# A change to a kernel

A Trainium2 kernel in raw Bass. Each change is traced through the code before it is run; then its result is given, and at the end why.

## The inputs

The reference program's inputs, by name, type and shape:

~~~text
x: float32 [32, 64, 1024]
itok_B_0_15: int32 [32]
itok_B_0_2: int32 [32]
itok_B_3_7: int32 [32]
L0_cond_weights: float32 [16, 64, 64]
L1_cond_weights: float32 [16, 64, 64]
L2_cond_W: float32 [1024, 1024]
L2_cond_lora_A: float32 [5, 1024, 32]
L2_cond_lora_B_w: float32 [1024, 32]
L3_cond_weight: float32 [8, 1024, 1024]
~~~

## The kernel

This version passes the check below. Parts that the changes do not touch are left out, as marked.

~~~python
# ... lines 1 to 4 stand in the diff
from concourse import mybir
F32 = mybir.dt.float32
F32R = mybir.dt.float32r
I32 = mybir.dt.int32
ALU = mybir.AluOpType
ACT = mybir.ActivationFunctionType
AX = mybir.AxisListType
P = 128
B, T, D = 32, 64, 1024
NC_, NL, R, NA = 16, 5, 32, 8
KT = D // P
PAIRS = B // 2
CH = 4
# ... lines 18 to 24 stand in the diff
LOOK = 2
RAW = 4
SEL = 4
RING = 12
# ... lines 29 to 34 stand in the diff
PLACE_A, PLACE_B, NEXT_A = (17, 2), (19, 2), (21, 2)
NEXT_B = PLACE_A
MORE = (23, 1)
# ... lines 38 to 44 left out
C_SIZE = C_SLOT + 3
# ... lines 46 to 57 left out
def build(nc, xt, indices, w0t, w1, wt, lora_a, lora_b, w3t, plan_c, eye_c, out):
    at = [1152]
    def sb(name, shape, dtype, offset=None):
        size = 4 * int(np.prod(shape[1:]))
        if offset is None:
            offset = at[0]
            at[0] += (size + 31) // 32 * 32
        return nc.alloc_sbuf_tensor_at(name, shape, dtype, offset=offset)
    xT = sb("xT", [P, KT, B * T], F32)
    aT_at = at[0]
    aT = sb("aT", [P, 2, KT, CT], F32R)
    ring_at = at[0]
    ring = sb("ring", [P, RING * UNIT], F32R)
    raw = sb("raw", [P, RAW, D], F32)
    stage_at = at[0]
    stage = sb("stage", [P, 2, D], F32)
    st_at = at[0]
    st = sb("st", [P, 2, 2, P], F32R)
    eye = sb("eye", [P, P + T], F32)
# ... lines 77 to 83 stand in the diff
    mix_tab = stage[:, 0, :]
    w1_s, w0_s = stage[:, 1, 0:D // 2], stage[:, 1, D // 2:D]
    by_parity = lambda ap: ap.rearrange("p g (c e n) -> p g c e n", e=2, n=T)
    mix_tab_of = lambda rows, e: by_parity(mix_tab[rows, :].rearrange("p (g n) -> p g n", g=2))[:, :, :, e, :]
# ... lines 88 to 94 stand in the diff
    assert b_at + 4 * 3 * CT <= ring_at
    tiles_of = lambda half: slice(HALF, KT) if half == 1 else slice(0, HALF)
    cols_of = lambda half: slice(D // 2, D) if half == 1 else slice(0, D // 2)
    chunk = lambda c: slice(CT * c, CT * (c + 1))
    four = lambda ap: ap.rearrange("p (k n) -> p k n", k=HALF)
# ... lines 100 to 107 stand in the diff
    both_of = lambda q: ring[:, 2 * UNIT * q:2 * UNIT * (q + 1)].rearrange("p (t k n) -> p t k n", t=2, k=HALF)
    kw = four(raw[:, 0:2, :].rearrange("p a n -> p (a n)"))
# ... lines 110 to 126 stand in the diff
    END_COLS = (slice(0, 512), slice(512, 768), slice(768, D))
    def end_acc(p, part):
        return (acc(p)[:, 0, :], acc(p)[:, 1, 0:256], acc(1 - p)[:, 1, 256:512])[part]
# ... lines 130 to 134 left out
    events = []
    low_events = lambda c: [("low", c, n) for n in range(CP)]
    events += [("P1", 0, o) for o in range(HALF)] + [("P1", 1, 0), ("P1", 1, 1)] + low_events(0)
# ... lines 138 to 154 stand in the diff
        if name not in sem:
            sem[name] = nc.alloc_semaphore(name)
        return sem[name]
    def wait_l2(eng, event):
        eng.wait_ge(s("l2"), at_event[event])
# ... lines 160 to 177 left out
    def get(word, field):
        return (word >> field[0]) & (2 ** field[1] - 1)
# ... lines 180 to 188 left out
    def end_slot(eng, n_slots):
        more = eng.snap(n_slots & (SURE - 1))
        m = within(eng, more + ENDS, ENDS, SLOTS - 1)
        half = within(eng, ((more + 1) >> 1) + ENDS // 2, ENDS // 2, (SLOTS - 1) // 2)
# ... lines 193 to 196 left out
    def out_part(row, part, rows=slice(0, T)):
        return out[bass.ds(row, 1), rows, END_COLS[part]].rearrange("a t d -> (a t) d")
    with nc.Block() as block:
        @block.sync
        def _(sp):
            block_of = lambda src, a, half: src[a:a + 1, 2 - half:3 - half].rearrange("a b k p n -> p (a b k) n")
            x_block = lambda half, c: block_of(xt, c, half)
# ... lines 204 to 210 stand in the diff
                    wait_l2(sp, w_last[w_before(w)])
                sp.dma_start(raw_of(w_slot(w)), w_block(out_half, in_half)).then_inc(s(f"w_in{w}"), 16)
            def load_stg(half, c):
                sp.dma_start(stg, x_block(half, c)).then_inc(s("stg"), 16)
            def load_kw(src):
                sp.dma_start(kw, src).then_inc(s("kw"), 16)
# ... lines 217 to 227 left out
            sp.dma_start(a_raw, lora_a).then_inc(s("stg"), 16)
            load_x(2, 2, 0)
            sp.dma_start(b_raw, lora_b).then_inc(s("kw"), 16)
# ... lines 231 to 265 stand in the diff
                e = sp.value_load(plan[0:1, bass.ds(n + ADAPTER, 1)], min_val=0, max_val=NA - 1)
                for t in range(t0, t0 + HALF):
                    sp.wait_ge(s("w_lo"), n * KT + (t + WBASE - RAW + 1))
                    src = w3t[bass.ds(e, 1), t * P:(t + 1) * P, :].rearrange("a p (q n) -> p (a q) n", q=2)
                    sp.dma_start(adapter_raw(t), src).then_inc(s(f"raw{t % RAW}"), 16)
            def first_adapters(k, t0):
# ... lines 272 to 278 stand in the diff
                    sp.dma_start(adapter_raw(t), src).then_inc(s(f"raw{t % RAW}"), 16)
            def store(p, word, name, summed=False):
                rows, single = batches(word), get(word, SINGLE)
# ... lines 282 to 345 left out
        def _(pool):
# ... lines 347 to 377 left out
            def mixers_last(word):
                cs = [pool.value_load(toks[0:1, 0, bass.ds(b, 1)], min_val=0, max_val=NC_ - 1) for b in batches(word)]
# ... lines 380 to 382 left out
                with pool.If(get(word, SINGLE) < 1):
# ... lines 384 to 387 left out
                    whole(slice(T, P), cs[1], slice(T, P)).then_inc(s("end_st"), 1)
                with pool.Else():
                    whole(slice(0, P), cs[0], slice(0, T)).then_inc(s("end_st"), 3)
            def w_eyes(dst, name):
                for k in range(HALF):
                    v = dst[:, k, P * k:P * (k + 1)]
# ... lines 394 to 401 stand in the diff
            pool.wait_ge(s("plan"), 1)
            pool.memset(last_mix[:, :], 0.0).then_inc(s("zeroed"), 1)
# ... lines 404 to 433 left out
        def _(act):
# ... lines 435 to 439 left out
            as_f32 = lambda ap: ap.bitcast(F32)
            def w_hi(w, src, ks=slice(0, HALF)):
                act.activation(hi_of(w_slot(w))[:, ks, :], src[:, ks, :], ACT.Copy).then_inc(s("w_hi"), ks.stop - ks.start)
            def x_hi(n, src, ks=slice(0, HALF)):
# ... lines 444 to 449 left out
            def x_loaded(n):
                act.wait_ge(s(f"x_in{n}"), 16)
                for ks in halves:
                    x_hi(n, raw_of(x_slot(n)), ks)
# ... lines 454 to 464 stand in the diff
                    l = act.value_load(toks[0:1, 1, b:b + 1], min_val=0, max_val=NL - 1)
                    act.activation(a_sel[:, pair % SEL, :, h, :, :].rearrange("p k t r -> p k (t r)"),
                                   as_f32(a_tab[:, bass.ds(l, 1), :, :, :].rearrange("p l k t r -> p (l k) (t r)")),
                                   ACT.Copy).then_inc(s("a_sel"), 1)
# ... lines 469 to 471 left out
            def low_cols(c):
                wait_l2(act, ("low", c, CP - 1))
                act.activation(low[:, :].rearrange("p (j n) -> p j n", n=P), low_parts_of(1), ACT.Copy).then_inc(s("low_cols"), 1)
            def low_highs(c):
# ... lines 476 to 482 stand in the diff
            def copy_out(event, phase, j, dst, name, os=range(HALF)):
                for o in os:
                    wait_l2(act, (event, j, o))
                    act.activation(dst[:, o, :], ps_l2(phase, j, o), ACT.Copy).then_inc(s(name), 1)
            t1 = lambda j, os=range(HALF): copy_out("P1", 0, j, out_block(2, j), "t1", os)
# ... lines 488 to 502 stand in the diff
                    wait_l2(act, w_last[w_before(w)])
                for ks in halves:
                    w_hi(w, raw_of(w_slot(w)) if src is None else src, ks)
            first_two, last_two = (0, 1), (2, 3)
# ... lines 507 to 523 left out
            for e in range(2):
                rows = slice(T * e, T * (e + 1))
                act.activation(mix_tab_of(rows, e), by_parity(ps_low[rows, :, :])[:, :, :, e, :], ACT.Copy).then_inc(s("mix_tab"), 1)
            act.wait_ge(s("kw"), 16)
            act.activation(b_split[:, :], b_raw, ACT.Copy, scale=0.5).then_inc(s("b_split"), 1)
            w_loaded(1)
            t1(0)
# ... lines 531 to 536 stand in the diff
            t1(1, first_two)
            for pair in range(4, 7):
# ... lines 539 to 548 left out
            c11(1, first_two)
            seed(0, last_two)
# ... lines 551 to 587 stand in the diff
                act.activation(dst, adapter_raw(t), ACT.Copy).then_inc(s("w_hi"), 1)
            wait_l2(act, ("C22", 1, 1))
# ... lines 590 to 603 left out
            def mixed_cols(p, word):
                single = get(word, SINGLE)
                with act.If(single < 1):
                    for h in range(2):
                        own, other = slice(h * T, (h + 1) * T), slice((1 - h) * T, (2 - h) * T)
# ... lines 609 to 695 left out
        def _(dve):
            as_f32 = lambda ap: ap.bitcast(F32)
            dve.wait_ge(s("x_in0_0"), 16)
            dve.tensor_copy(hi_of(x_slot(0))[:, 0, :], raw_of(x_slot(0))[:, 0, :]).then_inc(s("x_hi"), 1)
# ... lines 700 to 716 left out
            def x_lo(n, src=None, ks=slice(0, HALF)):
# ... lines 718 to 723 left out
            def w_los(w, src):
                for ks in halves:
                    w_lo(w, src, ks)
            def x_los(n, src=None):
                for ks in halves:
                    x_lo(n, src, ks)
            def t3(j):
                dve.wait_ge(s("keep"), 16 * (j + 1))
                dve.wait_ge(s("stg"), in_stg(f"B12_{j}"))
                dve.tensor_tensor(keep, keep, stg, ALU.subtract).then_inc(s("T3"), 1)
            def t2(j):
                dve.wait_ge(s("T3"), j + 1)
# ... lines 736 to 758 stand in the diff
                dve.wait_ge(s("kw"), 32)
                dve.tensor_tensor(kw, kw, w1t, ALU.add).then_inc(s("S2"), 1)
                dve.wait_ge(s("S2"), 1)
                dve.tensor_tensor(kw, kw, w2t, ALU.subtract).then_inc(s("S2"), 1)
            def s3():
# ... lines 764 to 779 stand in the diff
                    wait_l2(dve, (event, j, o))
                    dve.tensor_tensor(dst[:, o, :], ps_l2(phase, j, o), src[:, o, :], ALU.add).then_inc(s(name), 1)
            c22 = lambda j: add_out("C22", 2, j, out_block(2, j + 2), out_block(2, j + 2), "c22")
            c12 = lambda j: add_out("C12", 2, j, out_block(1, j + 2), out_block(1, j + 2), "c12")
# ... lines 784 to 793 left out
            def low_parts(c):
                low_sum(c)
                low_lows(c)
            def plan_steps():
                used, done = [C_SIZE], [0]
# ... lines 799 to 805 stand in the diff
                    dve.wait_ge(s("chain"), done[0])
                    done[0] += 1
                def tt(dst, a, b, op):
                    after()
                    dve.tensor_tensor(dst, a, b, op).then_inc(s("chain"), 1)
# ... lines 811 to 822 left out
                def turned(dst, src):
                    after()
                    dve.transpose(dst, src).then_inc(s("chain"), 1)
                def rows(ap, n):
                    return ap.unsqueeze(1).to_broadcast([B, n, ap.shape[1]])
                def cols(ap, m):
                    return ap.unsqueeze(2).to_broadcast([B, ap.shape[1], m])
# ... lines 830 to 836 stand in the diff
                total(a_own, row)
                cnt, half, occurs, key = cell(NA), cell(NA), cell(NA), cell(NA)
# ... lines 839 to 850 left out
                first, order, last = cell(NA), cell(NA), cell(NA)
# ... lines 852 to 938 left out
            def take(n=None):
                for _ in itertools.islice(making, n):
                    pass
# ... lines 942 to 945 left out
                dve.tensor_tensor(d, d, eye[:, 0:P], ALU.add).then_inc(s("A11"), 1)
# ... lines 947 to 967 left out
            for b, l in enumerate(loras):
                dve.tensor_copy(a_sel[:, b // 2, :, b % 2, :, :].rearrange("p k t r -> p k (t r)"),
                                as_f32(a_tab[:, bass.ds(l, 1), :, :, :].rearrange("p l k t r -> p (l k) (t r)")))\
                   .then_inc(s("a_sel0"), 1)
# ... lines 972 to 977 stand in the diff
            for n, (v, src) in enumerate(((b_split, b_raw), (b_diff, b_less))):
                if n:
                    dve.wait_ge(s("b_split"), 3)
# ... lines 981 to 986 stand in the diff
            x_los(3)
            s3()
# ... lines 989 to 993 left out
            x_los(5, keep)
            w_los(3, w2t)
# ... lines 996 to 1026 stand in the diff
                for t in range(*tiles):
                    dve.wait_ge(s("w_hi"), n * KT + (WBASE + t + 1))
                    dve.tensor_tensor(in_two(unit_of(t, 1)), adapter_raw(t), as_f32(in_two(unit_of(t, 0))), ALU.subtract)\
                       .then_inc(s("w_lo"), 1)
# ... lines 1031 to 1037 left out
            def rows_lo(p, r_hi):
                for h in range(2):
                    own, other = slice(h * T, (h + 1) * T), slice((1 - h) * T, (2 - h) * T)
# ... lines 1041 to 1083 left out
            for i in range(ENDS):
                earlier, word = step(i, earlier, word)
                if i == LOOK:
                    m, half, _, ahead = end_slot(dve, n_slots)
# ... lines 1088 to 1098 left out
        def _(pe):
            ones = lambda cols: nc.const_aps.tensor(1.0, [P, cols], mybir.dt.bfloat16)
            def warm(n, dst):
                for i in range(n):
# ... lines 1103 to 1111 stand in the diff
                for k in ks:
                    if whole_wait:
                        pe.wait_ge(s("w_lo"), HALF * w + (k // 2 + 1) * 2)
                        pe.wait_ge(s("x_lo"), HALF * n + (k // 2 + 1) * 2)
                    cs = slice(P * o, P * (o + 1))
                    pe.matmul(dst, hi_of(qw)[:, k, cs], hi_of(qx)[:, k, :], start=start and k == 0, stop=False, skip_group_check=True)
                    pe.matmul(dst, hi_of(qw)[:, k, cs], lo_of(qx)[:, k, :], start=False, stop=False, skip_group_check=True)
                    last = pe.matmul(dst, lo_of(qw)[:, k, cs], hi_of(qx)[:, k, :], start=False, stop=stop and k == HALF - 1,
                                     skip_group_check=True)
                return last
            def product(w, n, phase, j, start, stop, ready, os=range(HALF)):
                for o in os:
                    if start:
                        place_free(phase, j, o)
                    else:
                        pe.wait_ge(s(ready), HALF * j + o + 1)
                    main(w, n, ps_l2(phase, j, o), o, start, stop).then_inc(s("l2"), 1)
            def low_rank(c, upper, lower):
                if c:
                    pe.wait_ge(s("low_sum"), c)
                else:
                    pe.wait_ge(s("mix_tab"), 2)
                pe.wait_ge(s("x_lo"), HALF * (max(upper, lower) + 1))
                for j in range(CP):
                    pair = CP * c + j
                    pe.wait_ge(s("a_sel" if c else "a_sel0"), 2 * (pair + 1 - (CP if c else 0)))
                    for k in range(KT):
                        x = both_of(x_slot(upper if k >= HALF else lower))
                        last = pe.matmul(ps_low[:, j // 2, 2 * P * (j % 2):2 * P * (j % 2 + 1)],
                                         a_sel[:, pair % SEL, k, :, :, :].rearrange("p h t r -> p (h t r)"),
                                         x[:, :, k % HALF, P * j:P * (j + 1)], start=(k == 0), stop=(k == KT - 1))
                    last.then_inc(s("l2"), 1)
            def low_ready(c):
                pe.wait_ge(s("low_lo"), 2 * (c + 1))
# ... lines 1146 to 1151 stand in the diff
                return delta(b_split, D // 2 + P * o, j, ps_l2(phase, j, o)).then_inc(s("l2"), 1)
            def delta2(j, phase, o, stop=True):
                return delta(b_split, P * o, j, ps_l2(phase, j, o), stop).then_inc(s("l2"), 1)
            w, x = (hi_of(w_slot(0)), lo_of(w_slot(0))), (hi_of(x_slot(0)), lo_of(x_slot(0)))
            for k in range(HALF):
                for a, b in ((0, 0), (0, 1), (1, 0)):
# ... lines 1158 to 1168 left out
                    for o in (1, 2, 3, 0) if high and k == 0 else range(HALF):
                        if high and k == 0 and o == 0:
                            pe.wait_ge(s("w_hi"), 1)
                        last = pe.matmul(ps_l2(0, 0, o), w[a][:, k, P * o:P * (o + 1)], x[b][:, k, :],
# ... lines 1173 to 1176 left out
            for c in range(0, NC_ // 2, 2):
                two = slice(T * c, T * (c + 2))
                for g in range(2):
                    rows = slice(g * T, (g + 1) * T)
                    last = pe.matmul(ps_low[:, g, two], w0_s[rows, two], w1_s[rows, two], start=True, stop=True)
            last.then_inc(s("mm"), 2)
            product(0, 1, 0, 1, True, True, None, (0, 1))
            for j in range(2):
# ... lines 1185 to 1190 left out
                            low_ready(j)
                        delta1(j, 0, o - 1)
                delta1(j, 0, HALF - 1)
# ... lines 1194 to 1211 stand in the diff
                low_ready(2 + j)
                delta2(j, 2, 0)
                main(*p5, False, False, (2, 3))
                for o in range(1, HALF):
# ... lines 1216 to 1222 stand in the diff
            def slot_record(i):
                return record(slot_word(pe, i))
            def record(word):
                return (pe.snap(get(word, THIS) * KT), [ring_place(pe, word, f) for f in (PLACE_A, PLACE_B)],
                        get(word, SINGLE))
            def products(i, mine, passes, tiles):
                count8, offs, _ = mine
                for k in range(*tiles):
# ... lines 1231 to 1234 left out
                    for j, (start, part) in enumerate(passes):
# ... lines 1236 to 1238 left out
                        for n in range(2):
                            last = pe.matmul(acc(i)[:, n, :], x3_split(i, k, start, P),
# ... lines 1241 to 1397 left out
~~~

## The check

Each version is built for the chip and then run in the instruction-level simulator with its race detector on. The run must end, and the outputs must be finite and agree with the reference within bounds. A version can fail by a data race, a semaphore race, a deadlock, NaN or inf, wrong values, a read of memory that it has not written, or a refusal by the build. The simulator fills memory that was never written with NaN and refuses most reads of bytes that still belong to an earlier tile. The race detector takes semaphore waits and drains, with what follows from them, as order. Queue order serves between TensorE's matmuls and transposes, except in the row-tile case below; on another engine it does not order a compute instruction's write after an earlier compute instruction's read, whatever the distance. It also counts as data races, when nothing orders them, two engines on one PSUM bank and 32-partition quadrant, reads included; two matmuls from different row tiles of one tiling mode into one bank and quadrant; and two Pool instructions in which different Q7 cores both read or both write the same 16 partitions, the cores being counted from each operand's start partition. A wait on an engine's compute instruction covers its earlier compute instructions. Most reads of SBUF or PSUM bytes last written under another tensor's name are refused, padding included.

## Change 1, to the kernel above

~~~diff
--- before.py
+++ after.py
@@ -1,4 +1,5 @@
 import contextlib
+import functools
 import itertools
 import numpy as np
 import concourse.bass as bass
@@ -18,7 +19,7 @@
 CT = B * T // CH
 CB = B // CH
 CP = PAIRS // CH
-ITEMS, OPERANDS = 16, 7
+OPERANDS = 6
 SLOTS = B // 2 + NA // 2
 SURE = B // 2
 ENDS = SURE - 1
@@ -29,6 +30,7 @@
 UNIT = 2 * D
 HALF = KT // 2
 WARM = 18
+CELLS = 616
 BATCH0, BATCH1, SINGLE = (0, 5), (5, 5), (10, 1)
 LOAD_A, LOAD_B = (11, 1), (12, 1)
 THIS = (13, 4)
@@ -77,7 +79,8 @@
     plan = sb("plan", [1, HEAD + SLOTS], I32)
     toks = sb("toks", [1, 3, B], I32)
     cells_at = at[0]
-    cells = sb("cells", [B, 800], F32)
+    cells = sb("cells", [B, CELLS], F32)
+    leaf_b = sb("leaf_b", [P, 2 * P], F32R)
     last_mix = sb("last_mix", [P, P], F32, offset=cells_at)
     last_row = raw[:, 0, :]
     asked = sb("asked", [B, B], I32)
@@ -88,7 +91,9 @@
     b_split = sb("b_split", [P, D], F32R, offset=stage_at + 4 * D)
     low = sb("low", [P, CT], F32, offset=st_at)
     a_tab = sb("a_tab", [P, NL, KT, 2, R], F32R, offset=aT_at)
-    a_sel = sb("a_sel", [P, SEL, KT, 2, 2, R], F32R, offset=aT_at + 4 * NL * KT * 2 * R)
+    sel_at = aT_at + 4 * NL * KT * 2 * R
+    a_sel = sb("a_sel", [P, SEL, KT, 2, 2, R], F32R, offset=sel_at)
+    leaf_sel = sb("leaf_sel", [P, 6, 2, 2 * P], F32R, offset=sel_at)
     b_at = aT_at + 4 * (NL * KT * 2 * R + SEL * KT * 4 * R)
     b_diff = sb("b_diff", [P, CT], F32R, offset=b_at)
     low_split = sb("low_split", [P, 2, CT], F32R, offset=b_at + 4 * CT)
@@ -100,8 +105,8 @@
     ring_f = sb("ring_f", [P, RING * UNIT], F32, offset=ring_at)
     def out_block(half, c):
         return xT[:, tiles_of(half), chunk(c)]
-    w_slot = lambda w: (1, 0, 2, 1, 0, 2, 1)[w]
-    x_slot = lambda n: 3 + n % 3
+    w_slot = lambda w: (1, 0, 2, 1, 2, 1)[w]
+    x_slot = lambda n: (3, 4, 5, 3, 4, 5, 3, 4, 5, 4, 3, 4, 5, 3)[n]
     hi_of = lambda q: four(ring[:, 2 * UNIT * q:2 * UNIT * q + UNIT])
     lo_of = lambda q: four(ring[:, 2 * UNIT * q + UNIT:2 * UNIT * (q + 1)])
     raw_of = lambda q: four(ring_f[:, 2 * UNIT * q + UNIT:2 * UNIT * (q + 1)])
@@ -110,17 +115,55 @@
     stg = four(raw[:, 2:4, :].rearrange("p a n -> p (a n)"))
     b_raw = raw[:, 0, :]
     b_less = raw[:, 1, 0:CT]
+    leaf_b_raw = raw[:, 1, CT:CT + 2 * P]
     a_raw = raw[:, 2:4, :].rearrange("p a n -> p (a n)")[:, 0:NL * KT * R]
     w1t, w2t, keep, b11 = out_block(2, 2), out_block(2, 3), out_block(1, 3), out_block(1, 2)
+    later = w2t
+    t4_of = lambda j: out_block(2, j)
+    x8_raw = raw_of(1)
+    a22 = raw_of(0)
+    quarter = lambda o, i: a22[:, 2 * (i - 1):2 * i, 2 * P * (o - 1):2 * P * o]
+    as_leaf_w = lambda ap: ap.rearrange("p (k n) -> p k n", k=2)
+    first_unit = [as_leaf_w(ring[:, D // 2 * n:D // 2 * (n + 1)]) for n in range(4)]
+    a22_r = four(ring[:, UNIT:2 * UNIT])
+    quarter_r = lambda o, i: a22_r[:, 2 * (i - 1):2 * i, 2 * P * (o - 1):2 * P * o]
+    LEAF_RAW = {"A11": (1, 1), "A12": (1, 2), "A21": (2, 1), "A22": (2, 2),
+                "S1": (2, 2), "S2": (2, 2), "S3": (2, 1), "S4": (1, 2)}
+    leaf_w_raw = lambda name: quarter(*LEAF_RAW[name])
+    sel_part = lambda n: leaf_sel[:, n, :, :]
+    leaf_w = {"A11": (sel_part(0), quarter_r(1, 1)), "S1": (sel_part(1), sel_part(2)), "A12": (sel_part(3), sel_part(4)),
+              "S2": (sel_part(5), quarter_r(2, 2)), "S3": (first_unit[2], quarter_r(2, 1)),
+              "S4": (first_unit[3], quarter_r(1, 2)), "A22": (first_unit[0], first_unit[1])}
+    block4 = lambda i, j: t4_of(j - 1)[:, 2 * (i - 1):2 * i, :]
+    leaf_x_raw = {"B11": block4(1, 1), "T1": block4(1, 1), "T3": block4(1, 2), "B21": block4(2, 1), "T4": block4(2, 1),
+                  "B22": block4(2, 2), "T2": block4(2, 2)}
+    LEAF_UNITS = {"B11": 10, "T1": 11, "B21": 6, "T3": 7, "T2": 8, "B22": 9, "T4": 2}
+    x_parts = lambda u: [ring[:, UNIT * u + D * n:UNIT * u + D * (n + 1)].rearrange("p (k n) -> p k n", k=2) for n in range(2)]
+    leaf_x = {name: x_parts(u) for name, u in LEAF_UNITS.items()}
+    LEAF = (("L1", "A11", "B11"), ("L5", "S1", "T1"), ("L2", "A12", "B21"), ("L6", "S2", "T2"), ("L3", "S4", "B22"),
+            ("L7", "S3", "T3"), ("L4", "A22", "T4"))
+    nth = lambda order, name: order.index(name) + 1
+    in_w_hi = functools.partial(nth, ("A22", "A12", "A11", "S1", "S3", "S2", "S4"))
+    in_x_hi = functools.partial(nth, ("B11", "T1", "B21", "T3", "B22", "T2", "T4"))
+    in_leaf_w = functools.partial(nth, ("lo A22", "S1", "lo S1", "S3", "S2", "lo A12", "S4", "lo A11", "lo S3", "lo S2", "lo S4"))
+    in_leaf_x = functools.partial(nth, ("lo B11", "T1", "lo T1", "T3", "lo B21", "lo T3", "lo B22", "T2", "lo T2", "T4", "lo T4"))
     def unit(g, part):
         return ring[:, g * UNIT + part * D:g * UNIT + (part + 1) * D]
     ps = [nc.alloc_psum_tensor(f"ps{i}", [P, 2, 512], F32) for i in range(4)]
     ps_low = ps[2]
     l2_banks = [ps[i][:, j, :] for i in (0, 1, 3) for j in range(2)]
     NB = len(l2_banks)
-    FINAL = ("c11", "c21", "c12")
+    LEAF_AT = 4 * HALF
     def ps_l2(phase, j, o):
         return l2_banks[(HALF * (2 * phase + j) + o) % NB]
+    ps_x, ps_y, ps_z = ([l2_banks[(LEAF_AT + 2 * n + o) % NB] for o in range(2)] for n in range(3))
+    def bank_free(n):
+        for name, first, count in (("c11", 0, KT), ("u3", KT, KT), ("R11", LEAF_AT, 2), ("R21", LEAF_AT + 2, 2),
+                                   ("R12", LEAF_AT + 4, 2), ("c12", LEAF_AT + NB, KT)):
+            if first <= n - NB < first + count:
+                return s(name), n - NB - first + 1
+    def nth_bank(phase, j, o):
+        return HALF * (2 * phase + j) + o + (NB if phase == 2 else 0)
     def acc(i):
         return ps[(1, 3)[i % 2]]
     mixed_ps = [ps[0], ps[2]]
@@ -138,17 +181,19 @@
     events += [("C11", 0, o) for o in range(HALF)] + [("P1", 1, 2), ("P1", 1, 3)] + low_events(1)
     events += [("C11", 1, o) for o in range(HALF)]
     for j in range(2):
-        events += [(name, j, o) for name in ("P6", "P7", "C21") for o in range(HALF)]
+        events += [(name, j, o) for name in ("P6", "P7") for o in range(HALF)]
+    events += [(name, 0, o) for name, _, _ in LEAF for o in range(2)]
     for j in range(2):
         events += low_events(2 + j)
         events += [(name, j, o) for name in ("C22", "C12") for o in range(HALF)]
     at_event = {e: n + 1 for n, e in enumerate(events)}
-    x_last = [("low", 0, 3), ("low", 1, 3), ("C11", 0, 3), ("C11", 1, 3), ("P6", 0, 3), ("P7", 0, 3), ("C21", 0, 3),
-              ("P6", 1, 3), ("P7", 1, 3), ("C21", 1, 3), ("C22", 0, 1), ("low", 2, 3), ("C12", 0, 3),
-              ("C22", 1, 1), ("low", 3, 3), ("C12", 1, 3)]
-    w_last = [("P1", 1, 3), ("C11", 1, 3), ("P6", 1, 3), ("P7", 1, 3), ("C21", 1, 3), ("C22", 1, 1), ("C12", 1, 3)]
+    x_last = [("low", 0, 3), ("low", 1, 3), ("C11", 0, 3), ("C11", 1, 3), ("P6", 0, 3), ("P7", 0, 3), ("P6", 1, 3), ("P7", 1, 3),
+              ("C22", 0, 1), ("low", 2, 3), ("C12", 0, 3), ("C22", 1, 1), ("low", 3, 3), ("C12", 1, 3)]
+    x_before = lambda n: {8: ("L5", 0, 1), 9: ("L3", 0, 1), 10: ("L7", 0, 1), 11: x_last[9], 12: x_last[8],
+                          13: x_last[10]}.get(n) or x_last[n - 3]
+    w_last = [("P1", 1, 3), ("C11", 1, 3), ("P6", 1, 3), ("P7", 1, 3), ("C22", 1, 1), ("C12", 1, 3)]
     w_before = lambda w: max(v for v in range(w) if w_slot(v) == w_slot(w))
-    IN_STG = ("a", "B12_0", "B12_1", "B11_1", "B11_0 again", "B22_0", "B11_1 again", "B22_1")
+    IN_STG = ("a", "B12_0", "B12_1", "B11_0 again", "B22_0", "B11_1 again", "B22_1")
     in_stg = lambda name: 16 * (IN_STG.index(name) + 1)
     sem = {}
     def s(name):
@@ -204,7 +249,7 @@
             w_block = lambda out_half, in_half: block_of(wt, 2 - out_half, in_half)
             def load_x(n, half, c):
                 if n >= 3:
-                    wait_l2(sp, x_last[n - 3])
+                    wait_l2(sp, x_before(n))
                 sp.dma_start(raw_of(x_slot(n)), x_block(half, c)).then_inc(s(f"x_in{n}"), 16)
             def load_w(w, out_half, in_half):
                 if w >= 3:
@@ -231,35 +276,45 @@
             load_w(1, 1, 2)
             sp.dma_start(w1t, w_block(2, 1)).then_inc(s("w1t"), 16)
             sp.dma_start(w2t, w_block(1, 1)).then_inc(s("w2t"), 16)
+            def load_later(half, c):
+                sp.dma_start(later, x_block(half, c)).then_inc(s("later"), 16)
             sp.wait_ge(s("b_split"), 4)
+            sp.wait_ge(s("leaf_b"), 3)
             load_kw(w_block(2, 2))
             load_x(3, 2, 1)
             load_keep(2)
             sp.wait_ge(s("a_tab"), 2)
             load_stg(1, 2)
             sp.dma_start(b11, x_block(1, 0)).then_inc(s("b11"), 16)
-            load_w(4, 2, 2)
-            load_x(6, 2, 0)
+            wait_l2(sp, ("C11", 1, 3))
+            sp.dma_start(a22, w_block(2, 2)).then_inc(s("a22"), 16)
+            sp.wait_ge(s("seed"), HALF)
+            sp.dma_start(t4_of(0), x_block(2, 0)).then_inc(s("B21_0"), 16)
             sp.wait_ge(s("x_lo"), HALF * 6)
             load_keep(3)
+            sp.wait_ge(s("w_lo"), HALF * 4)
+            load_later(1, 1)
             sp.wait_ge(s("T4"), 1)
             load_stg(1, 3)
-            sp.wait_ge(s("T3"), 2)
-            load_stg(1, 1)
-            load_x(9, 2, 1)
+            sp.wait_ge(s("T2"), 2)
+            load_later(2, 1)
+            sp.wait_ge(s("x_lo"), HALF * 7)
             sp.wait_ge(s("T4"), 2)
             load_stg(1, 0)
-            load_w(5, 1, 1)
-            load_x(10, 1, 2)
-            load_x(11, 1, 2)
+            load_w(4, 1, 1)
+            wait_l2(sp, w_last[3])
+            sp.dma_start(x8_raw, x_block(1, 2)).then_inc(s("x_in8"), 16)
+            load_x(9, 1, 2)
             sp.wait_ge(s("T1"), 1)
             load_stg(2, 2)
-            load_w(6, 1, 2)
+            sp.wait_ge(s("x_lo"), HALF * 9)
+            wait_l2(sp, ("L4", 0, 1))
+            load_w(5, 1, 2)
             sp.wait_ge(s("S4"), 1)
             load_kw(x_block(1, 3))
-            sp.wait_ge(s("x_lo"), HALF * 13)
+            sp.wait_ge(s("x_lo"), HALF * 11)
             load_stg(1, 1)
-            load_x(14, 1, 3)
+            load_x(12, 1, 3)
             sp.wait_ge(s("T1"), 2)
             load_stg(2, 3)
             def load_adapter(n, t0):
@@ -272,7 +327,7 @@
                 e = head(sp, ADAPTER + k, 0, NA - 1)
                 for t in range(t0, t0 + HALF):
                     if k == 0 and t < RAW:
-                        sp.wait_ge(s("x_lo"), HALF * (14 if t < 2 else 16))
+                        sp.wait_ge(s("x_lo"), HALF * (12 if t < 2 else 14))
                     else:
                         sp.wait_ge(s("w_lo"), KT * k + t + WBASE - RAW + 1)
                     src = w3t[bass.ds(e, 1), t * P:(t + 1) * P, :].rearrange("a p (q n) -> p (a q) n", q=2)
@@ -394,8 +449,8 @@
                     pool.tensor_tensor(v, v, eye[:, 0:P], ALU.add).then_inc(s(name), 1)
             pool.wait_ge(s("S3"), 1)
             w_eyes(w2t, "S3")
-            pool.wait_ge(s("w_in4"), 16)
-            w_eyes(raw_of(w_slot(4)), "A22")
+            pool.wait_ge(s("a22"), 16)
+            w_eyes(a22, "A22")
             pool.wait_ge(s("low_lo"), 2 * CH)
             pool.wait_ge(s("low_hi"), 5 * CH)
             pool.memset(st[:, :, :, :].bitcast(F32), 0.0).then_inc(s("zeroed"), 1)
@@ -454,11 +509,13 @@
             def x_from(n, src, name, value):
                 act.wait_ge(s(name), value)
                 if src is not None:
-                    wait_l2(act, x_last[n - 3])
+                    wait_l2(act, x_before(n))
                 for ks in halves:
                     x_hi(n, raw_of(x_slot(n)) if src is None else src, ks)
-            def select(pair):
-                if pair >= SEL:
+            def select(pair, leaf=None):
+                if leaf:
+                    wait_l2(act, leaf)
+                elif pair >= SEL:
                     wait_l2(act, ("low", (pair - SEL) // CP, (pair - SEL) % CP))
                 for h in range(2):
                     b = 2 * pair + h
@@ -476,7 +533,7 @@
                 j = c % 2
                 act.wait_ge(s("low_sum"), c + 1)
                 if c >= 2:
-                    wait_l2(act, ("C21", j, HALF - 1))
+                    wait_l2(act, ("L4" if j == 0 else "L3", 0, 1))
                 for h, src, dst, n in ((0, 0, 0, 2), (1, 2, 2, 1), (1, 2, 0, 2), (0, 0, 3, 1), (1, 2, 3, 1)):
                     act.activation(of_batch(low_split[R * dst:R * (dst + n), j, :], h),
                                    of_batch(low[R * src:R * (src + n), :], h), ACT.Copy).then_inc(s("low_hi"), 1)
@@ -488,15 +545,32 @@
             c11 = lambda j, os=range(HALF): copy_out("C11", 0, j, out_block(1, j), "c11", os)
             u2 = lambda j, os=range(HALF): copy_out("P6", 1, j, out_block(1, j + 2), "u2", os)
             u3 = lambda j, os=range(HALF): copy_out("P7", 1, j, out_block(2, j + 2), "u3", os)
-            def c21(j, os=range(HALF)):
-                act.wait_ge(s("seed"), HALF * (j + 1))
-                copy_out("C21", 1, j, out_block(2, j), "c21", os)
             def seed(j, os):
                 for o in os:
-                    n = HALF * (2 + j) + o - NB
                     act.wait_ge(s("t1"), HALF * j + o + 1)
-                    act.wait_ge(s(FINAL[n // KT]), n % KT + 1)
+                    act.wait_ge(*bank_free(nth_bank(1, j, o)))
                     act.activation(ps_l2(1, j, o), out_block(2, j)[:, o, :], ACT.Copy).then_inc(s("seed"), 1)
+            def leaf_w_hi(name):
+                act.activation(leaf_w[name][0], leaf_w_raw(name), ACT.Copy).then_inc(s("leaf_w_hi"), 1)
+            def leaf_w_sum_hi(name):
+                act.wait_ge(s("leaf_w"), in_leaf_w(name))
+                leaf_w_hi(name)
+            def leaf_x_hi(name, before, sum_of=None):
+                wait_l2(act, before)
+                if sum_of is None:
+                    act.wait_ge(s("T4"), 2 if name == "B22" else 1)
+                else:
+                    act.wait_ge(s("leaf_x"), in_leaf_x(sum_of))
+                act.activation(leaf_x[name][0], leaf_x_raw[name], ACT.Copy).then_inc(s("leaf_x_hi"), 1)
+            def leaf_seed():
+                for o in range(2):
+                    wait_l2(act, ("L1", 0, o))
+                    act.wait_ge(*bank_free(LEAF_AT + 2 + o))
+                    act.activation(ps_y[o], ps_x[o], ACT.Copy).then_inc(s("leaf_seed"), 1)
+            def leaf_out(event, src, dst, name):
+                for o in range(2):
+                    wait_l2(act, (event, 0, o))
+                    act.activation(dst[:, o, :], src[o], ACT.Copy).then_inc(s(name), 1)
             def w_from(w, src, name, value):
                 act.wait_ge(s(name), value)
                 if w >= 3 and src is not None:
@@ -531,6 +605,8 @@
             low_cols(0)
             act.wait_ge(s("b_less"), 1)
             act.activation(b_diff[:, :], b_less, ACT.Copy, scale=0.5).then_inc(s("b_split"), 1)
+            act.wait_ge(s("leaf_b"), 1)
+            act.activation(leaf_b[:, :], leaf_b_raw, ACT.Copy, scale=0.5).then_inc(s("leaf_b"), 1)
             low_highs(0)
             act.wait_ge(s("a_tab"), 2)
             act.wait_ge(s("toks"), 16)
@@ -551,37 +627,55 @@
             x_from(5, keep, "T3", 1)
             c11(1, last_two)
             w_from(3, w2t, "S3", HALF + 1)
-            u2(0)
-            x_from(6, None, "T4", 1)
-            w_from(4, None, "A22", HALF)
+            act.wait_ge(s("A22"), HALF)
+            wait_l2(act, ("low", 1, 3))
+            for name in ("A22", "A12", "A11"):
+                leaf_w_hi(name)
+            u2(0, first_two)
+            leaf_w_sum_hi("S1")
+            leaf_w_sum_hi("S3")
+            leaf_w_sum_hi("S2")
+            u2(0, last_two)
+            leaf_w_sum_hi("S4")
+            x_from(6, stg, "T2", 2)
             u3(0, first_two)
-            for pair in range(8, 12):
-                select(pair)
             seed(1, first_two)
-            u3(0, last_two)
-            x_from(7, stg, "T2", 2)
-            c21(0, first_two)
+            x_from(7, keep, "T3", 2)
+            u3(0, (2,))
             seed(1, last_two)
-            x_from(8, keep, "T3", 2)
-            c21(0, last_two)
-            act.wait_ge(s("x_lo"), HALF * 9)
-            u2(1)
-            x_from(9, None, "T4", 2)
-            u3(1)
-            w_from(5, None, "S1", 2)
-            x_from(10, None, "T1", 1)
-            c21(1, first_two)
-            x_loaded(11)
-            c21(1, (2,))
-            x_from(12, stg, "stg", in_stg("B22_0"))
-            c21(1, (3,))
-            w_from(6, None, "S4", 1)
+            u3(0, (3,))
+            leaf_x_hi("B11", x_last[5])
+            act.wait_ge(s("x_lo"), HALF * 8)
+            u2(1, (0,))
+            leaf_x_hi("T1", x_last[5], "T1")
+            u2(1, (1, 2, 3))
+            leaf_x_hi("B21", x_last[6])
+            leaf_x_hi("T3", x_last[6], "T3")
+            act.wait_ge(s("T4"), 2)
+            u3(1, first_two)
+            w_from(4, None, "S1", 2)
+            u3(1, last_two)
+            leaf_x_hi("B22", x_last[7])
+            leaf_seed()
+            leaf_x_hi("T2", x_last[7], "T2")
+            act.wait_ge(s("leaf_x"), in_leaf_x("T4"))
+            leaf_out("L5", ps_z, out_block(2, 1)[:, 2:4, :], "R22")
+            leaf_x_hi("T4", w_last[3], "T4")
+            x_from(8, x8_raw, "T1", 1)
+            leaf_out("L6", ps_y, out_block(2, 1)[:, 0:2, :], "U2")
+            for pair in range(8, 10):
+                select(pair, ("L6", 0, 1))
+            x_from(10, stg, "stg", in_stg("B22_0"))
+            for pair in range(10, 12):
+                select(pair, ("L6", 0, 1))
+            x_loaded(9)
+            w_from(5, None, "S4", 1)
             low_out(2)
             for pair in range(12, 16):
                 select(pair)
-            x_from(13, kw, "T1", 2)
-            x_loaded(14)
-            x_from(15, stg, "stg", in_stg("B22_1"))
+            x_from(11, kw, "T1", 2)
+            x_loaded(12)
+            x_from(13, stg, "stg", in_stg("B22_1"))
             low_out(3)
             def adapter_hi(t, dst, count8):
                 act.wait_ge(s("a_eye"), count8 + (t + 1))
@@ -736,23 +830,62 @@
                 if j == 0:
                     dve.wait_ge(s("b11"), 16)
                 else:
-                    dve.wait_ge(s("stg"), in_stg("B11_1"))
-                dve.tensor_tensor(stg, stg if j else b11, keep, ALU.add).then_inc(s("T2"), 1)
+                    dve.wait_ge(s("later"), 16)
+                dve.tensor_tensor(stg, later if j else b11, keep, ALU.add).then_inc(s("T2"), 1)
             def t4(j):
-                n = 6 + 3 * j
-                dve.wait_ge(s(f"x_in{n}"), 16)
+                if j == 0:
+                    dve.wait_ge(s("B21_0"), 16)
+                else:
+                    dve.wait_ge(s("later"), 32)
+                    dve.wait_ge(s("seed"), 2 * HALF)
                 dve.wait_ge(s("T2"), j + 1)
-                v = raw_of(x_slot(n))
-                dve.tensor_tensor(v, v, stg, ALU.subtract).then_inc(s("T4"), 1)
+                dve.tensor_tensor(t4_of(j), later if j else t4_of(0), stg, ALU.subtract).then_inc(s("T4"), 1)
             def t1(j):
                 dve.wait_ge(s("stg"), in_stg(f"B11_{j} again"))
                 if j == 0:
-                    dve.wait_ge(s("x_in10"), 16)
-                    v = raw_of(x_slot(10))
+                    dve.wait_ge(s("x_in8"), 16)
+                    v = x8_raw
                 else:
                     dve.wait_ge(s("kw"), 48)
                     v = kw
                 dve.tensor_tensor(v, v, stg, ALU.subtract).then_inc(s("T1"), 1)
+            def leaf_w_sum(name, a, b, op):
+                dve.tensor_tensor(leaf_w_raw(name), a, b, op).then_inc(s("leaf_w"), 1)
+            def leaf_w_lo(name):
+                dve.wait_ge(s("leaf_w_hi"), in_w_hi(name))
+                hi, lo = leaf_w[name]
+                dve.tensor_tensor(lo, leaf_w_raw(name), as_f32(hi), ALU.subtract).then_inc(s("leaf_w"), 1)
+            def leaf_w_first():
+                leaf_w_lo("A22")
+                dve.wait_ge(s("leaf_w"), in_leaf_w("lo A22"))
+                leaf_w_sum("S1", quarter(2, 1), quarter(2, 2), ALU.add)
+                leaf_w_lo("S1")
+                leaf_w_sum("S3", quarter(1, 1), quarter(2, 1), ALU.subtract)
+                dve.wait_ge(s("leaf_w"), in_leaf_w("lo S1"))
+                leaf_w_sum("S2", quarter(2, 2), quarter(1, 1), ALU.subtract)
+            def leaf_w_rest():
+                leaf_w_lo("A12")
+                dve.wait_ge(s("leaf_w"), in_leaf_w("lo A12"))
+                leaf_w_sum("S4", quarter(1, 2), quarter(2, 2), ALU.subtract)
+                for name in ("A11", "S3", "S2", "S4"):
+                    dve.wait_ge(s("leaf_w"), in_leaf_w("S4"))
+                    leaf_w_lo(name)
+            def leaf_x_sum(name, a, b, op, after):
+                dve.wait_ge(s("leaf_x"), in_leaf_x(after))
+                dve.tensor_tensor(leaf_x_raw[name], a, b, op).then_inc(s("leaf_x"), 1)
+            def leaf_x_lo(name):
+                dve.wait_ge(s("leaf_x_hi"), in_x_hi(name))
+                hi, lo = leaf_x[name]
+                dve.tensor_tensor(lo, leaf_x_raw[name], as_f32(hi), ALU.subtract).then_inc(s("leaf_x"), 1)
+            def leaf_add(event, src, other, dst, name, after=None):
+                for o in range(2):
+                    if after is not None:
+                        dve.wait_ge(s(after[0]), after[1] + o)
+                    if event is not None:
+                        wait_l2(dve, (event, 0, o))
+                    dve.tensor_tensor(dst[:, o, :], src[o], other[:, o, :], ALU.add).then_inc(s(name), 1)
+            def tiles2(ap):
+                return [ap[:, o, :] for o in range(2)]
             def s2():
                 dve.wait_ge(s("w1t"), 16)
                 dve.wait_ge(s("w2t"), 16)
@@ -764,16 +897,16 @@
                 dve.wait_ge(s("S2"), 2)
                 dve.tensor_tensor(w2t, w2t, w1t, ALU.subtract).then_inc(s("S3"), 1)
             def s1():
-                dve.wait_ge(s("w_in5"), 16)
-                v = raw_of(w_slot(5))
+                dve.wait_ge(s("w_in4"), 16)
+                v = raw_of(w_slot(4))
                 dve.tensor_tensor(v, v, kw, ALU.add).then_inc(s("S1"), 1)
                 dve.wait_ge(s("S1"), 1)
-                at_diag = (2 * w_slot(5) + 1) * UNIT
+                at_diag = (2 * w_slot(4) + 1) * UNIT
                 v = ring_f[:, at_diag:at_diag + HALF * (D // 2 + P)].rearrange("p (k n) -> p k n", k=HALF)[:, :, 0:P]
                 dve.tensor_tensor(v, v, eye[:, 0:P].unsqueeze(1).to_broadcast([P, HALF, P]), ALU.add).then_inc(s("S1"), 1)
             def s4():
-                dve.wait_ge(s("w_in6"), 16)
-                v = raw_of(w_slot(6))
+                dve.wait_ge(s("w_in5"), 16)
+                v = raw_of(w_slot(5))
                 dve.tensor_tensor(v, v, kw, ALU.subtract).then_inc(s("S4"), 1)
             def add_out(event, phase, j, src, dst, name, os=range(HALF)):
                 for o in os:
@@ -799,7 +932,7 @@
                 def cell(*shape):
                     n = int(np.prod(shape))
                     used[0] += n
-                    assert used[0] <= 800
+                    assert used[0] <= CELLS
                     ap = cells[:, used[0] - n:used[0]]
                     return ap if len(shape) == 1 else ap.rearrange("p (n m) -> p n m", m=shape[1])
                 def after():
@@ -830,7 +963,7 @@
                 e, bat, tri = cells[:, C_E:C_E + NA], cells[:, C_B:C_B + B], cells[:, C_TRI:C_TRI + B]
                 slot, first_of, second_of = (cells[:, C_SLOT + i:C_SLOT + i + 1] for i in range(3))
                 ahead, factors = cells[:, C_AHEAD:C_AHEAD + 3], cells[:, C_PUT:C_PUT + 3]
-                a, a_own, row, grid = cell(B), cell(1), cell(B), cell(NA * B)
+                a, a_own, row, grid = asked[:, :].bitcast(F32), cell(1), cell(B), cell(NA * B)
                 copy(a, asked[:, :])
                 tt(row, a, eye[0:B, 0:B], ALU.mult)
                 yield
@@ -972,6 +1105,7 @@
             w_los(1, raw_of(w_slot(1)))
             dve.wait_ge(s("kw"), 16)
             dve.tensor_tensor(b_less, b_raw[:, cols_of(1)], b_raw[:, cols_of(2)], ALU.subtract).then_inc(s("b_less"), 1)
+            dve.tensor_tensor(leaf_b_raw, b_raw[:, 0:2 * P], b_raw[:, 2 * P:4 * P], ALU.subtract).then_inc(s("leaf_b"), 1)
             low_sum(0)
             dve.wait_ge(s("b_split"), 2)
             dve.wait_ge(s("b_less"), 1)
@@ -981,6 +1115,9 @@
                 dve.scalar_tensor_tensor(v[3 * R:, :], src[3 * R:, :], 0.5, as_f32(v[3 * R:, :]),
                                          ALU.mult, ALU.subtract).then_inc(s("b_split"), 1)
             low_lows(0)
+            dve.wait_ge(s("leaf_b"), 2)
+            dve.scalar_tensor_tensor(leaf_b[3 * R:, :], leaf_b_raw[3 * R:, :], 0.5, as_f32(leaf_b[3 * R:, :]),
+                                     ALU.mult, ALU.subtract).then_inc(s("leaf_b"), 1)
             dve.wait_ge(s("consts"), 32)
             take(2)
             s2()
@@ -996,31 +1133,49 @@
             take(4)
             mix_twice()
             t4(0)
-            x_los(6)
-            w_los(4, raw_of(w_slot(4)))
+            leaf_w_first()
             t3(1)
             t2(1)
-            x_los(7, stg)
-            x_los(8, keep)
+            x_los(6, stg)
+            leaf_w_rest()
+            x_los(7, keep)
             take(6)
             t4(1)
+            leaf_x_lo("B11")
+            leaf_x_sum("T1", block4(1, 2), block4(1, 1), ALU.subtract, "lo B11")
+            leaf_x_lo("T1")
+            leaf_x_sum("T3", block4(2, 2), block4(1, 2), ALU.subtract, "T1")
+            take()
+            leaf_x_lo("B21")
+            leaf_x_lo("T3")
+            s1()
+            w_los(4, raw_of(w_slot(4)))
+            leaf_x_lo("B22")
+            leaf_x_sum("T2", block4(2, 2), block4(1, 1), ALU.subtract, "lo B22")
+            leaf_x_lo("T2")
+            leaf_x_sum("T4", block4(2, 1), block4(2, 2), ALU.subtract, "T2")
+            leaf_x_lo("T4")
+            t1(0)
+            v11, v21, v12, v22 = (out_block(2, 2 + j)[:, 2 * q:2 * q + 2, :] for j in range(2) for q in range(2))
+            r11, r21, r12, r22 = (out_block(2, j)[:, 2 * q:2 * q + 2, :] for j in range(2) for q in range(2))
+            x_los(8, x8_raw)
+            leaf_add("L2", ps_x, v11, r11, "R11", ("u3", 1))
+            leaf_add(None, tiles2(r22), v22, r22, "V22", ("R22", 1))
+            leaf_add(None, tiles2(r12), v12, r12, "V12", ("U2", 1))
+            leaf_add("L3", ps_z, r12, r12, "R12", ("V12", 1))
+            leaf_add("L7", ps_y, r22, r22, "U3", ("V22", 1))
+            x_los(10, stg)
+            leaf_add("L4", ps_y, v21, r21, "R21")
             x_los(9)
-            s1()
-            t1(0)
+            s4()
+            low_parts(2)
             w_los(5, raw_of(w_slot(5)))
-            x_los(10)
-            x_los(11)
-            x_los(12, stg)
-            s4()
-            take()
-            low_parts(2)
-            w_los(6, raw_of(w_slot(6)))
             c22(0)
             t1(1)
-            x_los(13, kw)
-            x_los(14)
+            x_los(11, kw)
+            x_los(12)
             c12(0)
-            x_los(15, stg)
+            x_los(13, stg)
             low_parts(3)
             c22(1)
             def adapter_lo(tiles, n, unit_of):
@@ -1103,9 +1258,27 @@
                     pe.matmul(dst, ones(P), ones(2 * P), start=True, stop=True)
             warm(WARM, ps[3][:, 0, 0:2 * P])
             def place_free(phase, j, o):
-                n = HALF * (2 * phase + j) + o - NB
-                if n >= 0:
-                    pe.wait_ge(s(FINAL[n // KT]), n % KT + 1)
+                free = bank_free(nth_bank(phase, j, o))
+                if free:
+                    pe.wait_ge(*free)
+            def leaf(nth, dst, start, ready=None, extra=()):
+                name, w, x = LEAF[nth]
+                (w_hi, w_lo), (x_hi, x_lo) = leaf_w[w], leaf_x[x]
+                pe.wait_ge(s("leaf_w"), in_leaf_w("lo " + w))
+                pe.wait_ge(s("leaf_x"), in_leaf_x("lo " + x))
+                for o in range(2):
+                    if ready is not None:
+                        pe.wait_ge(*ready(o))
+                    for k in range(2):
+                        cs = slice(P * o, P * (o + 1))
+                        pe.matmul(dst[o], w_hi[:, k, cs], x_hi[:, k, :], start=start and k == 0, stop=False, skip_group_check=True)
+                        pe.matmul(dst[o], w_hi[:, k, cs], x_lo[:, k, :], start=False, stop=False, skip_group_check=True)
+                        last = pe.matmul(dst[o], w_lo[:, k, cs], x_hi[:, k, :], start=False, stop=k == 1 and not extra,
+                                         skip_group_check=True)
+                    if extra:
+                        lhs, col, j = extra
+                        last = delta(lhs, col + P * o, j, dst[o])
+                    last.then_inc(s("l2"), 1)
             def main(w, n, dst, o, start, stop, ks=range(HALF)):
                 whole_wait = o == 0
                 qw, qx = w_slot(w), x_slot(n)
@@ -1146,6 +1319,8 @@
                 pe.wait_ge(s("low_hi"), 5 * (c + 1))
                 if c in (0, 2):
                     pe.wait_ge(s("b_split"), 4 if c else 3)
+                if c == 0:
+                    pe.wait_ge(s("leaf_b"), 3)
             def delta(lhs, col, j, dst, stop=True):
                 return pe.matmul(dst, lhs[:, col:col + P], low_split[:, j, :], start=False, stop=stop, skip_group_check=True)
             def delta1(j, phase, o):
@@ -1194,18 +1369,21 @@
                 if j == 0:
                     product(0, 1, 0, 1, True, True, None, (2, 3))
             for j in range(2):
-                product(2, 4 + 3 * j, 1, j, False, True, "seed")
-                product(3, 5 + 3 * j, 1, j, False, True, "u2")
-                for o in range(HALF):
-                    pe.wait_ge(s("u3"), HALF * j + o + 1)
-                    main(4, 6 + 3 * j, ps_l2(1, j, o), o, False, False)
-                    delta2(j, 1, o)
+                product(2, 4 + 2 * j, 1, j, False, True, "seed")
+                product(3, 5 + 2 * j, 1, j, False, True, "u2")
+            leaf(0, ps_x, True, lambda o: bank_free(LEAF_AT + o))
+            leaf(1, ps_z, True, lambda o: bank_free(LEAF_AT + 4 + o), (b_split, 2 * P, 1))
+            leaf(2, ps_x, False, lambda o: (s("leaf_seed"), o + 1), (b_split, 0, 0))
+            leaf(3, ps_y, False, lambda o: (s("leaf_seed"), o + 1))
+            leaf(4, ps_z, False, lambda o: (s("R22"), o + 1), (leaf_b, 0, 1))
+            leaf(5, ps_y, False, lambda o: (s("U2"), o + 1))
+            leaf(6, ps_y, False, lambda o: (s("U3"), o + 1), (b_split, 2 * P, 0))
             for j in range(2):
                 for o in range(HALF):
                     place_free(2, j, o)
                     if o == 2:
-                        low_rank(2 + j, 11 + 3 * j, 12 + 3 * j)
-                    p5 = (5, 10 + 3 * j, ps_l2(2, j, o), o)
+                        low_rank(2 + j, 9 + 3 * j, 10 + 3 * j)
+                    p5 = (4, 8 + 3 * j, ps_l2(2, j, o), o)
                     if o < HALF - 1:
                         main(*p5, True, False)
                 main(*p5, True, False, (0, 1))
@@ -1216,7 +1394,7 @@
                     delta2(j, 2, o)
                 for o in range(HALF):
                     pe.wait_ge(s("c22"), HALF * j + o + 1)
-                    last = main(6, 12 + 3 * j, ps_l2(2, j, o), o, False, False)
+                    last = main(5, 10 + 3 * j, ps_l2(2, j, o), o, False, False)
                     if j == 1:
                         last.then_inc(s("steps"), 1)
                     delta(b_diff, P * o, j, ps_l2(2, j, o)).then_inc(s("l2"), 1)
~~~

### Trace

1. Hunks in order.
- Header and constants: `functools`, `OPERANDS = 6`, `ITEMS` gone, `CELLS = 616`.
- SBUF: `cells` shrinks, `leaf_b` [P,256] is new, `leaf_sel` lies over `a_sel`.
- Slots: new `w_slot` and `x_slot` tables.
- Leaf names: quarters of `a22` (ring unit 1), unit 0, units 2 and 6 to 11, orders of `leaf_w`, `leaf_x`, `leaf_w_hi`, `leaf_x_hi`, and `bank_free`.
- Events: `C21` leaves, seven leaves of two events enter; `x_last`, `x_before`, `w_last`, `IN_STG` follow.
- SP: loads of `a22`, `B21_0`, `later`, x8, w4, w5.
- Pool: `w_eyes(a22)`.
- ACT: leaf highs, seed, copies, and reordered `x_from`.
- DVE: leaf sums and lows, leaf adds, `asked` as float.
- PE: `leaf(...)` and new operand numbers.

2. Space. From 1152: xT 65536, aT 32768, ring 98304, raw 16384, stage 8192, st 2048, eye 768 give 225152 bytes. `cells` 2464, `leaf_b` 1024, `toks` 384 and `asked` 128 give 229152. 224 KiB is 229376, so `plan` may take about 200 bytes, about 50 words for HEAD + 20. HEAD is left out, as is the number of cells taken against 616. Neither is guessed at.

3. Does the overlay of `leaf_sel` fit? It has 6*2*256 = 3072 floats and `a_sel` has 4096, so `b_diff` is untouched. ACT waits on ("low", 1, 3) before the first write. Pairs 8 to 11 wait on ("L6", 0, 1), and sel parts 0 to 5 serve L1, L5, L2 and L6. It closes there.

4. PSUM. `ps_x` is banks 16, 17 mod 6 = 4, 5; `ps_y` 0, 1; `ps_z` 2, 3. `bank_free(16)` gives u3 >= 3, `bank_free(20)` u3 >= 7, `bank_free(18)` u3 >= 5. Phase 2 uses n = 22..29: R11 1, 2, then R21 1, 2, then R12 1, 2, then c12 1, 2. These match the previous users. The ACT-written seed in `ps_y` accumulates because ACT does not change the bits and the earlier full-width matmuls left them set, as the Trainium skill's PSUM page states. L2 and L6 wait on `leaf_seed`, L3 on R22, L7 on U2, L4 on U3, so no two engines share a bank there.

5. Algebra. `ps_x` = L1 + L2 is C11. `ps_y` = L1 + L6, then + L7, then + L4 (T4 has the sign B21 - T2) is C21. `ps_z` = L5 + L3, plus U2, is C12. R22 = L5 plus U3 is C22. The low-rank parts: L5 carries `(b_split, 2 * P, 1)` into C22 and C12, and L3's `leaf_b` changes it to columns 0..255 for C12. Values agree.

6. Weight leaf sums on DVE. `leaf_w` order: lo A22 1, S1 2, lo S1 3, S3 4, S2 5, lo A12 6, S4 7, lo A11 8, then 9, 10, 11. S1 overwrites quarter(2,2) after `in_leaf_w("lo A22")` = 1. S3 overwrites quarter(2,1), read by the S1 sum, which is covered through S1's high on ACT and the wait in `leaf_w_lo("S1")`. S2 waits for 3. Memory hazards close. `leaf_w_first` makes increments 1 to 5; only `leaf_w_rest` makes 6 and 7.

7. Can the two queues meet these waits? ACT after w3:
`for name in ("A22", "A12", "A11"): leaf_w_hi(name)`, `u2(0, first_two)`, highs of S1 (leaf_w >= 2), S3 (>= 4), S2 (>= 5), `u2(0, last_two)`, `leaf_w_sum_hi("S4")` (>= 7), then `x_from(6, stg, "T2", 2)`.
DVE: `t4(0)`, `leaf_w_first()`, `t3(1)`, `t2(1)`, `x_los(6, stg)`, `leaf_w_rest()`.
First trip: leaf_w_hi = 1 lets lo A22 run, leaf_w = 1; S1 gives 2; ACT makes S1's high (hi = 4); lo S1 gives 3; S3 4; S2 5. ACT makes the highs of S3 and S2, then copies u2 1 to 4 once P6 of j = 0 is done. P6 needs x4 and w2 only. ACT then stands at leaf_w >= 7 with the value 5.

8. Does DVE reach the S4 sum? `t3(1)` needs keep 32 and stg 48; SP loads them after x_lo >= 24 and T4 >= 1, both met. `t2(1)` needs later 16, loaded after w_lo >= 16, met by `w_los(3, w2t)`. T2 becomes 2. Next is `x_los(6, stg)`, whose low part is taken against the high part of x6 in slot 3. The body of `x_lo` is left out, but a low part needs its high part; the analogous printed `leaf_w_lo` waits for it. The only producer of x6's highs is ACT's `x_from(6, stg, "T2", 2)`, placed behind `leaf_w_sum_hi("S4")`.

9. The cycle: ACT waits for leaf_w >= 7 before x6's highs; DVE waits for x6's highs before `leaf_w_rest()`, which holds the sole S4 sum (`leaf_w_sum("S4", quarter(1, 2), quarter(2, 2), ALU.subtract)`). Could another increment lift leaf_w from 5 to 7? Every increment comes from `leaf_w_sum` and `leaf_w_lo`, called only in those two functions. Could another engine make x6's highs? DVE's printed copy serves x0 and no other printed line names n = 6. The Trainium skill's PSUM page gives ACT and DVE strict FIFO queues, so nothing passes the waits. The cycle stands on every schedule, unless the unseen `x_lo` has no wait, which would be a race instead.

10. Remaining places. X leaf order agrees on both engines (highs B11, T1, B21, T3, B22, T2, T4). T1 reads block4(1,2) after the wait on lo B11, a later DVE instruction than `t4(1)`. Highs and lows of x10 before x9 agree on both engines; a count wait of 44 for x10 would only also await x9, whose load needs L3. x8 in unit 3 waits on P7 j = 1, and w5 there waits x_lo >= 36. Slots 3, 4 and 5 wait on L7, L3 and L5, their last leaf readers. `low_split` rewrites wait on L4 (j = 0) and L3 (j = 1), the last deltas. c22 overwrites v only after PE has passed R21 >= 2. These close.

11. Weighing: space and cell count are open but not shown to fail, and algebra, banks and buffer reuse hold. The cross-wait between `leaf_w_sum_hi("S4")` and `x_los(6, stg)` depends on no timing and comes before any leaf product. The forecast is a deadlock.

Verdict before the run: it deadlocks (chance of passing: 4 in 100).

### Result

The version deadlocked.

~~~text
DeadlockException: Deadlock detected!
simulate(): machine quiescent with 6 timeline(s) still parked — deadlock:
  Core 0: DVE waits for ACT, ACT waits for DVE.
  The program has branches, so an instruction said to be still to come may never run.
  Core 0: DVE is stuck at I-11332 (EventSemaphore, just before kernel.py:815): x_hi (Sem171) is 24 and must be >= 26. ACT I-7016 (Activation, kernel.py:499) would add 2, but comes 2 instructions after I-7013, where ACT is stuck; 15 more instructions would add to it.
  Core 0: ACT is stuck at I-7013 (Activation, kernel.py:554): leaf_w (Sem184) is 5 and must be >= 7. DVE I-11337 (TensorTensor, kernel.py:857) would add 1, but comes 4 instructions after I-11332, where DVE is stuck; 5 more instructions would add to it.
  Core 0: PL is stuck at I-3734 (EventSemaphore, just before kernel.py:456): low_lo (Sem155) is 4 and must be >= 8. DVE I-11554 (TensorTensor, kernel.py:925) would add 1, but comes 128 instructions after I-11332, where DVE is stuck; 3 more instructions would add to it.
  Core 0: PE is stuck at I-16025 (EventSemaphore, just before kernel.py:1290): seed (Sem124) is 4 and must be >= 5. ACT I-7024 (Activation, kernel.py:552) would add 1, but comes 7 instructions after I-7013, where ACT is stuck; 3 more instructions would add to it.
  Core 0: SP is stuck at I-111 (EventSemaphore, just before kernel.py:259): x_lo (Sem126) is 24 and must be >= 28. DVE I-11333 (TensorTensor, kernel.py:815) would add 2, but comes 1 instruction after I-11332, where DVE is stuck; 15 more instructions would add to it.
~~~

## Trying a fix

Step 9 found this cycle. ACT, needing leaf_w 7 with 5 present, is stuck in leaf_w_sum_hi("S4"); DVE, needing x_hi 26 with 24 present, is stuck in x_los(6, stg). The x6 highs need only T2, so they can go before S4. PL, PE and SP wait downstream.

~~~diff
--- before.py
+++ after.py
@@ -637,6 +637,6 @@
             leaf_w_sum_hi("S2")
             u2(0, last_two)
+            x_from(6, stg, "T2", 2)
             leaf_w_sum_hi("S4")
-            x_from(6, stg, "T2", 2)
             u3(0, first_two)
             seed(1, first_two)
~~~

With T2 at 2, ACT now makes x6's highs first; DVE takes their lows, then adds lo A12 and S4, lifting leaf_w to 7. The leaf_w_hi order is unchanged, with S4 still seventh, so its counts hold. The later leaf waits traced by hand also close. The risk is a hidden race or wrong value in the rest of the leaf phase, which the run never reached, or a wait in a left-out helper. Chance of passing: 73 in 100.

The patched version passed the check.

The pass confirms that the swap cures the cycle; the patched version was not run on a chip. The cause says x6's highs "need only T2", but `x_from` also runs `wait_l2(act, x_before(n))`, which for x6 is ("C11", 1, 3). S4's high part now queues behind x6's, and every wait of the change stays. By the printed orders, `leaf_w_rest()` before `x_los(6, stg)` would be another place; no run tested it.

## Why change 1 failed

The deciding rule comes from the Trainium skill's PSUM page: ScalarE and VectorE queues are strict FIFO, so work behind a parked wait cannot start. Before the change no leaf step stood between `u2(0)` and `x_from(6, None, "T4", 1)`, so x6's high parts waited for no count that DVE raised after `x_los(6)`. A chip would hang too, since these are unsatisfiable semaphore waits (not run).

The trace in hindsight. Steps 7 to 9 decided it, with the right cause and the values 5 and 7. One step is false. Step 7 says "P6 needs x4 and w2 only", but `product(2, 4 + 2 * j, 1, j, False, True, "seed")` also waits for seed 1 to 4 at j = 0. The message's seed value of 4 shows that these were met, so the finding stands. The same step also places all four u2 copies after the highs of S3 and S2, although its own list has `u2(0, first_two)` before S1's high. PE has reached the wait for seed >= 5, past the j = 0 products that wait for those four copies, so this slip changes nothing.

Step 8 inferred the wait in `x_lo`, whose body is left out, and step 9 kept a race open if it had none; the message shows the wait. Step 2 left space and the cell count open. The version was built and simulated, and the patch touches neither, so both fit. The failing run did not reach the buffer reuse of step 10. The patched version leaves those lines unchanged and passed.

To carry over. When paired high and low steps are interleaved across two in-order engines, list each engine's waits and increments in issue order and check that no wait on one engine precedes the work the other needs before it can make that count.
